# A change to a kernel

A Trainium2 kernel in raw Bass. Each change is traced through the code before it is run; then its result is given, and at the end why.

## The inputs

The reference program's inputs, by name, type and shape:

~~~text
x: float32 [4, 512, 128, 64]
L0_conv_ln_attn_g: float32 [8192]
L0_conv_ln_attn_b: float32 [8192]
L0_conv_ln_freq_g: float32 [8192]
L0_conv_ln_freq_b: float32 [8192]
L0_conv_ln_time_g: float32 [8192]
L0_conv_ln_time_b: float32 [8192]
L0_conv_Wk: float32 [8192, 64]
L0_conv_Wv: float32 [8192, 64]
L0_conv_Wr: float32 [8192, 64]
L0_conv_Wo: float32 [64, 8192]
L0_conv_w_decay: float32 [64]
L0_conv_freq_W: float32 [64, 64, 3]
L0_conv_freq_b: float32 [64]
L0_conv_time_W: float32 [8192, 1, 3]
L0_conv_time_b: float32 [8192]
L0_conv_time_ln_g: float32 [8192]
L0_conv_time_ln_b: float32 [8192]
L0_conv_ffn_W1: float32 [64, 256]
L0_conv_ffn_b1: float32 [256]
L0_conv_ffn_W2: float32 [256, 64]
L0_conv_ffn_b2: float32 [64]
L1_conv_ln_attn_g: float32 [8192]
L1_conv_ln_attn_b: float32 [8192]
L1_conv_ln_freq_g: float32 [8192]
L1_conv_ln_freq_b: float32 [8192]
L1_conv_ln_time_g: float32 [8192]
L1_conv_ln_time_b: float32 [8192]
L1_conv_Wk: float32 [8192, 64]
L1_conv_Wv: float32 [8192, 64]
L1_conv_Wr: float32 [8192, 64]
L1_conv_Wo: float32 [64, 8192]
L1_conv_w_decay: float32 [64]
L1_conv_freq_W: float32 [64, 64, 3]
L1_conv_freq_b: float32 [64]
L1_conv_time_W: float32 [8192, 1, 3]
L1_conv_time_b: float32 [8192]
L1_conv_time_ln_g: float32 [8192]
L1_conv_time_ln_b: float32 [8192]
L1_conv_ffn_W1: float32 [64, 256]
L1_conv_ffn_b1: float32 [256]
L1_conv_ffn_W2: float32 [256, 64]
L1_conv_ffn_b2: float32 [64]
~~~

## The kernel

This version passes the check below. Lines that stand in the diff are not repeated here, as marked.

~~~python
import concourse.bass as bass
from concourse import mybir
from contextlib import ExitStack
F32 = mybir.dt.float32
ALU = mybir.AluOpType
ACT = mybir.ActivationFunctionType
P = 128
LAYERS = 2
BATCH, TIME, FREQ, HID = 4, 512, 128, 64
D = FREQ * HID
STATE = 64
CH = D // P
T = 128
TPB = TIME // T
TILES = BATCH * TPB
GC = 8
NG = CH // GC
HC = GC // 2
NH = CH // HC
NU = 2 * NH
QC = 16
# ... lines 22 to 30 stand in the diff
    with ExitStack() as ctx:
        def sb(name, shape):
            return ctx.enter_context(nc.sbuf_tensor(name, shape, F32))
        def ps(name, shape):
            return ctx.enter_context(nc.psum_tensor(name, shape, F32))
        def sem(name):
            return ctx.enter_context(nc.semaphore(name))
        xt = [sb(f"xt{i}", [P, CH, T + 1]) for i in range(2)]
        to = sb("to", [P, CH + 2, T + 1])
        w_proj = sb("w_proj", [P, CH, 4 * STATE])
# ... lines 41 to 52 stand in the diff
        cols = sb("cols", [P, 8])
# ... lines 54 to 71 stand in the diff
        py = ps("py", [P, 2, 512])
        attn_ps, conv_ps = pf[:, 0], pf[:, 1]
        x_loaded = [[sem(f"x_loaded{i}_{q}") for q in range(NQ)] for i in range(2)]
# ... lines 75 to 80 stand in the diff
        proj_done = sem("proj_done")
        var_ready = sem("var_ready")
        rstd_ready = sem("rstd_ready")
        diag_ready = sem("diag_ready")
        rows_done = sem("rows_done")
        gate_in = sem("gate_in")
        gate_done = sem("gate_done")
        sr_ready = sem("sr_ready")
# ... lines 89 to 95 stand in the diff
        x1_done = sem("x1_done")
        z_ready = sem("z_ready")
        z_used = sem("z_used")
        conv_done = sem("conv_done")
        fo_done = sem("fo_done")
        x2_done = sem("x2_done")
        gram_done = sem("gram_done")
        to_done = sem("to_done")
        x3_done = sem("x3_done")
        up_done = sem("up_done")
        mid_done = sem("mid_done")
# ... lines 107 to 120 stand in the diff
                for q in range(NQ):
                    src = source[n, :, q * QC:(q + 1) * QC, :] if isinstance(n, int) else \
                        source[bass.ds(n, 1), :, q * QC:(q + 1) * QC, :].rearrange("o p c t -> p (o c) t")
                    sp.dma_start(xt[slot][:, q * QC:(q + 1) * QC, 0:T], src).then_inc(x_loaded[slot][q], 16)
            def store_x(target, slot, n, it):
                for q in range(NQ):
                    sp.wait_ge(x4_done, it * NH + (q + 1) * (QC // HC))
                    dst = target[n, :, q * QC:(q + 1) * QC, :] if isinstance(n, int) else \
                        target[bass.ds(n, 1), :, q * QC:(q + 1) * QC, :].rearrange("o p c t -> p (o c) t")
                    sp.dma_start(dst, xt[slot][:, q * QC:(q + 1) * QC, 0:T]).then_inc(stored[q], 16)
            def tile(source, target, base, slot, n, nxt):
                if not (isinstance(n, int) and n + base == 0):
                    for q in range(NQ):
                        sp.wait_ge(stored[q], (n + base) * 16)
                load_x(source, 1 - slot, nxt)
                store_x(target, slot, n, n + base)
            for layer in range(LAYERS):
                w, base = weights[layer], layer * TILES
                if layer:
# ... lines 140 to 152 stand in the diff
                    sp.dma_start(dst, src).then_inc(w_loaded, 16)
                    n += 1
                assert n == N_W_LOADS
                load_x(sources[layer], 0, 0)
                tile(sources[layer], targets[layer], base, 0, 0, 1)
                with sp.Fori(0, TILES // 2 - 1) as pair:
                    for k in range(1, 3):
                        tile(sources[layer], targets[layer], base, k % 2, pair * 2 + k, pair * 2 + (k + 1))
                tile(sources[layer], targets[layer], base, 1, TILES - 1, 0)
            for q in range(NQ):
                sp.wait_ge(stored[q], LAYERS * TILES * 16)
        @block.gpsimd
        def _(pool):
            nc.gpsimd.memset(ident[:, :], 0.0).then_inc(consts_set, 1)
            nc.gpsimd.memset(ones[:, :], 1.0).then_inc(consts_set, 1)
            nc.gpsimd.memset(stat[:, 15:16], -0.5).then_inc(consts_set, 1)
            nc.gpsimd.memset(to[:, 0, 0:T], 0.0).then_inc(consts_set, 1)
            nc.gpsimd.memset(to[:, CH + 1, 0:T], 0.0).then_inc(consts_set, 1)
            nc.gpsimd.memset(to[:, :, T:T + 1], 1.0).then_inc(consts_set, 1)
            nc.gpsimd.memset(xt[0][:, :, T:T + 1], 1.0).then_inc(consts_set, 1)
            nc.gpsimd.memset(xt[1][:, :, T:T + 1], 1.0).then_inc(consts_set, 1)
            pool.wait_ge(consts_set, 1)
# ... lines 175 to 188 stand in the diff
            def affine(dst, slot, c0, it, k, scale, bias):
                act.wait_ge(z_ready, it * (3 * NG) + (k + 1))
                for i in range(GC):
                    last = nc.scalar.activation(dst(i), z[:, slot, i, :], ACT.Identity,
                                                bias=bias[:, c0 + i:c0 + i + 1], scale=scale[:, c0 + i:c0 + i + 1])
                last.then_inc(z_used, 1)
            with act.Fori(0, LAYERS) as layer:
                act.wait_ge(w_loaded, (layer + 1) * (N_W_LOADS * 16))
# ... lines 197 to 208 stand in the diff
                        for j in (2 * s - 3, 2 * s - 2):
                            if 0 <= j < NH:
                                act.wait_ge(conv_done, it * NH + (j + 1))
                                if j >= 2:
                                    act.wait_ge(x2_done, it * NH + (j - 1))
                                nc.scalar.activation(fo[:, j % 2, :], conv_ps[:, j % 2, :], ACT.Gelu_apprx_tanh,
                                                     bias=cols[:, 0:1]).then_inc(fo_done, 1)
                    for s in range(NG):
                        affine(lambda i: to[:, 1 + GC * s + i, 0:T], s % 2, GC * s, it, NG + s, tap[:, 2], tap[:, 3])
                    for s in range(NG + 2):
                        if s < NG:
                            affine(lambda i: z[:, s % 2, i, :], s % 2, GC * s, it, 2 * NG + s, vec[:, G4], vec[:, B4])
                        if s >= 2:
                            for u in range(4 * (s - 2), 4 * (s - 1)):
                                act.wait_ge(up_done, it * NU + (u + 1))
                                if u >= 2:
# ... lines 225 to 234 stand in the diff
                def prep(ins):
                    step[0] += 1
                    ins.then_inc(prep_vec, 1)
# ... lines 238 to 344 stand in the diff
                                xh = x[:, HC * j:HC * (j + 1), 0:T]
# ... lines 346 to 359 stand in the diff
                            dve.wait_ge(z_used, it * (3 * NG) + (NG + g + 1))
                            cs = slice(GC * g, GC * (g + 1))
                            v.tensor_copy(ulast[:, cs, :], z[:, g % 2, :, T - 2:T]).then_inc(u_saved, 1)
                            tg = to[:, 1 + GC * g:1 + GC * (g + 1), :]
                            link(v.tensor_tensor(tg[:, :, 0:2], tg[:, :, 0:2], head[:, cs, :], ALU.add))
                            for back in (1, 2):
                                for i in range(GC):
                                    c = GC * g + i
                                    last = v.scalar_tensor_tensor(
                                        out=tg[:, i, back:T], in0=z[:, g % 2, i, 0:T - back],
                                        scalar=tap[:, 2 - back, c:c + 1], in1=tg[:, i, back:T],
                                        op0=ALU.mult, op1=ALU.add)
                                if back == 1:
                                    link(last)
                            last.then_inc(to_done, 1)
                    dve.wait_ge(u_saved, it * NG + NG)
                    link(v.tensor_tensor(head[:, :, 0], ulast[:, :, 0], tap[:, 0], ALU.mult))
                    link(v.tensor_tensor(head[:, :, 1], ulast[:, :, 1], tap[:, 1], ALU.mult))
# ... lines 378 to 390 stand in the diff
                            xg = x[:, GC * g:GC * (g + 1), 0:T]
                            v.tensor_tensor(xg, xg, z[:, g % 2], ALU.add).then_inc(x3_done, 1)
                        if s >= 3:
                            for j in (2 * (s - 3), 2 * (s - 3) + 1):
                                dve.wait_ge(down_done, it * NU + (2 * j + 2))
                                dve.wait_ge(x3_done, it * NG + (j // 2 + 1))
                                xh = x[:, HC * j:HC * (j + 1), 0:T]
# ... lines 398 to 461 stand in the diff
                                pe.wait_ge(z_used, it * (3 * NG) + min(HC * (j + 1) // GC + 1, NG))
                                if j >= 2:
                                    pe.wait_ge(fo_done, it * NH + (j - 1))
                                c = 1 + HC * j
                                mm(conv_ps[:, j % 2, :], w_main[:, :], to[:, c:c + HC, 0:T], start=True, stop=False)
                                mm(conv_ps[0:HID, j % 2, :], w_edge[HID:P, :], to[HID:P, c - 1:c + HC - 1, 0:T],
                                   start=False, stop=True)
                                mm(conv_ps[HID:P, j % 2, :], w_edge[0:HID, :], to[0:HID, c + 1:c + HC + 1, 0:T],
                                   start=False, stop=True).then_inc(conv_done, 1)
                        for j in (2 * (s - 2) - 3, 2 * (s - 2) - 2):
                            if 0 <= j < NH:
                                pe.wait_ge(x2_done, it * NH + (j + 1))
# ... lines 474 to 481 stand in the diff
                            pe.wait_ge(z_ready, it * (3 * NG) + (NG + 1))
# ... lines 483 to 489 stand in the diff
                            pe.wait_ge(x3_done, it * NG + (j // 2 + 1))
# ... lines 491 to 499 stand in the diff
                        if u + 1 < NU:
                            up(u + 1)
                        j, k = u // 2, u % 2
                        pe.wait_ge(mid_done, it * NU + (u + 1))
                        if k == 0 and j >= 2:
                            pe.wait_ge(x4_done, it * NH + (j - 1))
                        for par in range(2):
# ... lines 507 to 515 stand in the diff
    from concourse.bass_utils import run_bass_kernel_spmd
    nc = bacc.Bacc("TRN2", target_bir_lowering=False, num_devices=1)
    arrays = {}
    def dram(name, a):
        a = np.ascontiguousarray(a)
        arrays[name] = a
        return nc.dram_tensor(name, a.shape, F32, kind="ExternalInput").ap()
    x = np.asarray(inputs["x"]).reshape(BATCH, TPB, T, CH, P)
    x_in = dram("x_dram", x.transpose(0, 1, 4, 3, 2).reshape(TILES, P, CH, T))
    weights = []
    for layer in range(LAYERS):
        w = {k[len("L0_conv_"):]: np.asarray(a) for k, a in inputs.items() if k.startswith(f"L{layer}_conv_")}
        vecs = np.stack([w[k] for k in VECTORS] + [w["time_W"][:, 0, k] for k in range(3)])
        proj = np.concatenate([w["Wk"], w["Wv"], w["Wr"], w["Wo"].T], axis=1)
        zero = np.zeros(P, vecs.dtype)
        cols = np.stack([np.tile(w["freq_b"], 2), w["ffn_b1"][:P], w["ffn_b1"][P:], np.tile(w["ffn_b2"], 2),
                         np.tile(w["w_decay"], 2), zero, zero, zero], axis=1)
        weights.append({
            "vecs": dram(f"vecs{layer}_dram", vecs.reshape(len(vecs), CH, P).transpose(2, 0, 1)),
            "w_proj": dram(f"w_proj{layer}_dram", proj.reshape(CH, P, 4 * STATE).transpose(1, 0, 2)),
            "w_out": dram(f"w_out{layer}_dram",
                          w["Wo"].reshape(STATE, CH // 2, 2, P).transpose(2, 0, 1, 3).reshape(P, CH // 2, P)),
            "freq_w": dram(f"freq_w{layer}_dram", w["freq_W"].transpose(2, 1, 0)),
            "ffn_w1": dram(f"ffn_w1{layer}_dram", w["ffn_W1"]),
            "ffn_w2": dram(f"ffn_w2{layer}_dram", w["ffn_W2"]),
            "cols": dram(f"cols{layer}_dram", cols),
        })
    out = nc.dram_tensor("out_dram", [TILES, P, CH, T], F32, kind="ExternalOutput").ap()
    build(nc, x_in, out, weights)
    r = run_bass_kernel_spmd(nc, [arrays], core_ids=[0])
    y = r.results[0]["out_dram"].reshape(BATCH, TPB, P, CH, T)
    return np.ascontiguousarray(y.transpose(0, 1, 4, 3, 2).reshape(BATCH, TIME, FREQ, HID))
~~~

## The check

Each version is built for the chip and then run in the instruction-level simulator with its race detector on. The run must end, and the outputs must be finite and agree with the reference within bounds. A version can fail by a data race, a semaphore race, a deadlock, NaN or inf, wrong values, a read of memory that it has not written, or a refusal by the build. The simulator fills memory that was never written with NaN and refuses most reads of bytes that still belong to an earlier tile. The race detector takes semaphore waits and drains, with what follows from them, as order. Queue order serves between TensorE's matmuls and transposes, except in the row-tile case below; on another engine it does not order a compute instruction's write after an earlier compute instruction's read, whatever the distance. It also counts as data races, when nothing orders them, two engines on one PSUM bank and 32-partition quadrant, reads included; two matmuls from different row tiles of one tiling mode into one bank and quadrant; and two Pool instructions in which different Q7 cores both read or both write the same 16 partitions, the cores being counted from each operand's start partition. A wait on an engine's compute instruction covers its earlier compute instructions. Most reads of SBUF or PSUM bytes last written under another tensor's name are refused, padding included.

## Change 1, to the kernel above

~~~diff
--- before.py
+++ after.py
@@ -22,9 +22,13 @@
 NQ = CH // QC
 EPS = 1e-5
 LN_PER_TILE = 4
-PREP = 16
-CHAIN = 81
-(G1, B1, G2, B2, G3, B3, TB, G4, B4, W0, W1, W2) = range(12)
+LN_PER_LAYER = 2 + TILES * LN_PER_TILE
+PREP = 15
+CHAIN_B = 25
+CHAIN_BATCH = 1 + TPB * (56 + CHAIN_B)
+CHAIN_LAYER = CHAIN_B + BATCH * CHAIN_BATCH
+(G2, B2, G4, B4) = range(4)
+(G1, B1, G3, B3, TB, W0, W1, W2) = range(8)
 def build(nc, x_in, out, weights):
     x_mid = nc.dram_tensor("x_mid_dram", [TILES, P, CH, T], F32).ap()
     sources, targets = [x_in, x_mid], [x_mid, out]
@@ -41,12 +45,11 @@
         w_out = sb("w_out", [P, CH // 2, P])
         z = sb("z", [P, 2, GC, T])
         mid = sb("mid", [P, 2, 2, HC * T])
-        vec = sb("vec", [P, 12, CH])
+        vec = sb("vec", [P, 4, CH])
         tap = sb("tap", [P, 4, CH])
         head0 = sb("head0", [P, CH, 2])
         head = sb("head", [P, CH, 2])
-        ulast = sb("ulast", [P, CH, 2])
-        w_up = sb("w_up", [P, 4 * HID])
+        w_up = sb("w_up", [P, 2, 4 * HID])
         w_down = sb("w_down", [P, 2, HID])
         w_main = sb("w_main", [P, P])
         w_edge = sb("w_edge", [P, HID])
@@ -54,18 +57,22 @@
         ident = sb("ident", [P, P])
         ones = sb("ones", [P, P])
         diag = sb("diag", [P, 2 * T])
-        rows = sb("rows", [P, 3 * T])
+        rows = sb("rows", [P, 2 * T])
+        rows_b = sb("rows_b", [P, 3 * T])
         stat = sb("stat", [P, 16])
         proj_const = sb("proj_const", [P, 4])
         wo_sum = sb("wo_sum", [P, 1])
         gram_wo = sb("gram_wo", [STATE, 2 * STATE])
-        decay = sb("decay", [STATE, T])
         carry = sb("carry", [STATE, 1])
-        sr = sb("sr", [P, T])
+        sr = sb("sr", [P, 2 * T])
+        kv = sb("kv", [P, T])
+        states = sb("states", [STATE, T])
+        wox = sb("wox", [P, T])
+        rr = wox[0:STATE, :]
+        vlow = diag[0:STATE, 0:T]
+        ulast = rows_b[:, 2 * T:3 * T].rearrange("p (c i) -> p c i", i=2)
         fo = mid[:, 0, :, :]
-        tmp = mid[:, 1, :, :].rearrange("p a (b t) -> p (a b) t", t=T)
-        kv, rr, kvp, vlow, wox, quad, junk = (tmp[:, i, :] for i in range(7))
-        states = tmp[:, 7, :]
+        vecp = z[:, 0, 0:HC, :].rearrange("p a (b c) -> p (a b) c", c=CH)
         pa = ps("pa", [P, 512])
         pg = ps("pg", [P, 512])
         pf = ps("pf", [P, 2, 2, 512])
@@ -75,6 +82,7 @@
         stored = [sem(f"stored{q}") for q in range(NQ)]
         w_loaded = sem("w_loaded")
         consts_set = sem("consts_set")
+        zeros_set = sem("zeros_set")
         prep_vec = sem("prep_vec")
         prep_act = sem("prep_act")
         prep_mm = sem("prep_mm")
@@ -89,7 +97,6 @@
         gsr_done = sem("gsr_done")
         quad_ready = sem("quad_ready")
         sums_done = sem("sums_done")
-        prep_batch = sem("prep_batch")
         u_saved = sem("u_saved")
         chain = sem("chain")
         attn_done = sem("attn_done")
@@ -107,14 +114,11 @@
         down_done = sem("down_done")
         x4_done = sem("x4_done")
         block = ctx.enter_context(nc.Block())
-        N_W_LOADS = 16
-        def tile_loop(eng, body, per_batch=None):
+        N_W_LOADS = 17
+        def tile_loop(eng, body):
             with eng.Fori(0, BATCH) as b:
-                if per_batch is not None:
-                    per_batch(b)
-                with eng.Fori(0, TPB // 2) as pair:
-                    for slot in range(2):
-                        body(slot, b * (TPB // 2) + pair, b)
+                for k in range(TPB):
+                    body(k, b * TPB + k, b)
         @block.sync
         def _(sp):
             def load_x(source, slot, n):
@@ -140,13 +144,14 @@
                     for q in range(NQ):
                         sp.wait_ge(stored[q], base * 16)
                     sp.wait_ge(proj_done, layer * (TILES + 1))
+                    sp.wait_ge(diag_ready, layer * LN_PER_LAYER)
                 n = 0
                 for dst, src in [
-                    (vec[:, :, :], w["vecs"]), (cols[:, :], w["cols"]),
+                    (vec[:, :, :], w["vecs"][:, 0:4]), (vecp, w["vecs"][:, 4:12]), (cols[:, :], w["cols"]),
                     (w_main[0:HID, 0:HID], w["freq_w"][1]), (w_main[HID:P, HID:P], w["freq_w"][1]),
                     (w_main[HID:P, 0:HID], w["freq_w"][2]), (w_main[0:HID, HID:P], w["freq_w"][0]),
                     (w_edge[HID:P, :], w["freq_w"][0]), (w_edge[0:HID, :], w["freq_w"][2]),
-                    (w_up[0:HID, :], w["ffn_w1"]), (w_up[HID:P, :], w["ffn_w1"]),
+                    (w_up[0:HID, 0, :], w["ffn_w1"]), (w_up[HID:P, 1, :], w["ffn_w1"]),
                     (w_down[:, :, :], w["ffn_w2"].rearrange("(k p) n -> p k n", p=P)),
                     (w_out[:, :, :], w["w_out"]),
                 ] + [(w_proj[:, q * QC:(q + 1) * QC, :], w["w_proj"][:, q * QC:(q + 1) * QC, :]) for q in range(NQ)]:
@@ -175,14 +180,14 @@
             nc.gpsimd.affine_select(out=ident[:, :], in_=ident[:, :], compare_op=ALU.not_equal, fill=1.0,
                                     base=0, pattern=[[-1, P]], channel_multiplier=1).then_inc(consts_set, 1)
             with pool.Fori(0, LAYERS) as layer:
-                def tile(slot, m, b):
-                    n = 2 * m + slot
-                    it = layer * TILES + n
+                def rstd(number):
+                    pool.wait_ge(var_ready, number)
+                    nc.gpsimd.tensor_tensor(stat[:, 6:7], stat[:, 5:6], stat[:, 15:16], ALU.pow).then_inc(rstd_ready, 1)
+                for ln in range(2):
+                    rstd(layer * LN_PER_LAYER + (ln + 1))
+                with pool.Fori(0, TILES) as n:
                     for ln in range(LN_PER_TILE):
-                        pool.wait_ge(var_ready, it * LN_PER_TILE + (ln + 1))
-                        nc.gpsimd.tensor_tensor(stat[:, 6:7], stat[:, 5:6], stat[:, 15:16],
-                                                ALU.pow).then_inc(rstd_ready, 1)
-                tile_loop(pool, tile)
+                        rstd(layer * LN_PER_LAYER + n * LN_PER_TILE + (2 + ln + 1))
         N_CONSTS = 9
         @block.scalar
         def _(act):
@@ -197,12 +202,12 @@
                 nc.scalar.activation(cols[0:STATE, 5:6], cols[0:STATE, 4:5], ACT.Exp).then_inc(prep_act, 1)
                 act.wait_ge(prep_act, layer * 2 + 1)
                 nc.scalar.activation(cols[0:STATE, 6:7], cols[0:STATE, 5:6], ACT.Exp, scale=-1.0).then_inc(prep_act, 1)
-                def tile(slot, m, b):
-                    n = 2 * m + slot
+                def gate(ib):
+                    act.wait_ge(gate_in, ib + 1)
+                    nc.scalar.activation(rr, rr, ACT.Tanh, scale=0.5).then_inc(gate_done, 1)
+                gate(layer * (TILES + 1))
+                def tile(k, n, b):
                     it = layer * TILES + n
-                    act.wait_ge(gate_in, it + 1)
-                    nc.scalar.activation(rr[0:STATE, :], rr[0:STATE, :], ACT.Tanh,
-                                         scale=0.5).then_inc(gate_done, 1)
                     for s in range(NG + 2):
                         if s < NG:
                             affine(lambda i: to[:, 1 + GC * s + i, 0:T], s % 2, GC * s, it, s, vec[:, G2], vec[:, B2])
@@ -225,10 +230,17 @@
                                     act.wait_ge(down_done, it * NU + (u - 1))
                                 nc.scalar.activation(mid[:, u % 2], pf[:, u % 2], ACT.Gelu_apprx_tanh,
                                                      bias=cols[:, 1 + u % 2:2 + u % 2]).then_inc(mid_done, 1)
+                        if s == 4:
+                            gate(layer * (TILES + 1) + n + 1)
                 tile_loop(act, tile)
         @block.vector
         def _(dve):
             v = nc.vector
+            B_STEPS = (2, 3, 5, 6, 7, 8)
+            v.memset(w_up[HID:P, 0, :], 0.0).then_inc(zeros_set, 1)
+            v.memset(w_up[0:HID, 1, :], 0.0).then_inc(zeros_set, 1)
+            v.memset(sr[:, :], 0.0).then_inc(zeros_set, 1)
+            dve.wait_ge(zeros_set, 3)
             dve.wait_ge(consts_set, N_CONSTS)
             with dve.Fori(0, LAYERS) as layer:
                 step = [0]
@@ -238,107 +250,133 @@
                     if step[0] < PREP:
                         dve.wait_ge(prep_vec, layer * PREP + step[0])
                 dve.wait_ge(prep_act, layer * 2 + 2)
-                prep(v.tensor_scalar(decay[:, :], ones[0:STATE, :], cols[0:STATE, 6:7], None, ALU.mult))
                 dve.wait_ge(prep_mm, layer * 2 + 1)
                 prep(v.tensor_copy(proj_const[:, 0:2], pg[:, 0:2]))
                 for m in range(2):
                     prep(v.tensor_copy(gram_wo[:, m * STATE:(m + 1) * STATE], pg[0:STATE, 64:64 + STATE]))
                 prep(v.tensor_tensor(w_proj[:, :, 0:3 * STATE], w_proj[:, :, 0:3 * STATE],
-                                     vec[:, G1].unsqueeze(2).to_broadcast([P, CH, 3 * STATE]), ALU.mult))
+                                     vecp[:, G1].unsqueeze(2).to_broadcast([P, CH, 3 * STATE]), ALU.mult))
                 dve.wait_ge(prep_mm, layer * 2 + 2)
                 prep(v.tensor_scalar(proj_const[:, 2:4], pg[:, 2:4], -1.0, None, ALU.mult))
                 prep(v.tensor_copy(wo_sum[STATE:P, :], pg[STATE:P, 3:4]))
                 for k in range(3):
-                    prep(v.tensor_tensor(tap[:, k], vec[:, G3], vec[:, W0 + k], ALU.mult))
-                prep(v.tensor_tensor(tap[:, 3], vec[:, W0], vec[:, W1], ALU.add))
-                prep(v.scalar_tensor_tensor(out=head0[:, :, 0], in0=tap[:, 3], scalar=-1.0, in1=vec[:, B3],
+                    prep(v.tensor_tensor(tap[:, k], vecp[:, G3], vecp[:, W0 + k], ALU.mult))
+                prep(v.tensor_tensor(tap[:, 3], vecp[:, W0], vecp[:, W1], ALU.add))
+                prep(v.scalar_tensor_tensor(out=head0[:, :, 0], in0=tap[:, 3], scalar=-1.0, in1=vecp[:, B3],
                                             op0=ALU.mult, op1=ALU.mult))
-                prep(v.scalar_tensor_tensor(out=head0[:, :, 1], in0=vec[:, W0], scalar=-1.0, in1=vec[:, B3],
+                prep(v.scalar_tensor_tensor(out=head0[:, :, 1], in0=vecp[:, W0], scalar=-1.0, in1=vecp[:, B3],
                                             op0=ALU.mult, op1=ALU.mult))
-                prep(v.tensor_tensor(tap[:, 3], tap[:, 3], vec[:, W2], ALU.add))
-                prep(v.tensor_tensor(tap[:, 3], tap[:, 3], vec[:, B3], ALU.mult))
-                prep(v.tensor_tensor(tap[:, 3], tap[:, 3], vec[:, TB], ALU.add))
+                prep(v.tensor_tensor(tap[:, 3], tap[:, 3], vecp[:, W2], ALU.add))
+                prep(v.tensor_tensor(tap[:, 3], tap[:, 3], vecp[:, B3], ALU.mult))
+                prep(v.tensor_tensor(tap[:, 3], tap[:, 3], vecp[:, TB], ALU.add))
                 assert step[0] == PREP
-                def new_batch(b):
-                    dve.wait_ge(prep_vec, (layer + 1) * PREP)
-                    v.memset(carry[:, :], 0.0).then_inc(prep_batch, 1)
-                    v.tensor_copy(head[:, :, :], head0[:, :, :]).then_inc(prep_batch, 1)
-                def tile(slot, m, b):
-                    n = 2 * m + slot
+                MEAN, SQ, NVAR, VAR, RSTD = 0, 1, 4, 5, 6
+                def chain_from(start, n_chain):
+                    def link(ins, wait=True):
+                        n_chain[0] += 1
+                        ins.then_inc(chain, 1)
+                        if wait:
+                            dve.wait_ge(chain, start + n_chain[0])
+                    return link
+                def gram_stats(link, bank, at):
+                    link(v.scalar_tensor_tensor(out=bank[:, at:at + T], in0=bank[:, at:at + T], scalar=1.0 / D,
+                                                in1=ident[:, :], op0=ALU.mult, op1=ALU.mult,
+                                                accum_out=stat[:, SQ:SQ + 1]))
+                    link(v.tensor_scalar(stat[:, MEAN:MEAN + 1], bank[:, at + T:at + T + 1], 1.0 / D, None, ALU.mult))
+                def stats_to_diag(link, ln):
+                    link(v.scalar_tensor_tensor(out=stat[:, NVAR:NVAR + 1], in0=stat[:, MEAN:MEAN + 1],
+                                                scalar=stat[:, MEAN:MEAN + 1], in1=stat[:, SQ:SQ + 1],
+                                                op0=ALU.mult, op1=ALU.subtract))
+                    link(v.tensor_scalar(stat[:, NVAR:NVAR + 1], stat[:, NVAR:NVAR + 1], -1.0, 0.0, ALU.mult, ALU.max))
+                    v.tensor_scalar(stat[:, VAR:VAR + 1], stat[:, NVAR:NVAR + 1], EPS, None,
+                                    ALU.add).then_inc(var_ready, 1)
+                    link(v.tensor_scalar(diag[:, T:2 * T], ident[:, :], stat[:, MEAN:MEAN + 1], None, ALU.mult))
+                    dve.wait_ge(rstd_ready, ln + 1)
+                    v.tensor_scalar(diag[:, 0:T], ident[:, :], stat[:, RSTD:RSTD + 1], None,
+                                    ALU.mult).then_inc(diag_ready, 1)
+                def take_rows(link, ln, dst, wait=True):
+                    dve.wait_ge(rows_done, ln + 1)
+                    link(v.tensor_copy(dst, pg[:, 2 * T:4 * T]), wait)
+                def b_segments(link, ib, ln, first):
+                    def stats_of_x():
+                        dve.wait_ge(proj_done, ib + 1)
+                        gram_stats(link, pa, 2 * T)
+                        stats_to_diag(link, ln)
+                    def project_and_scan():
+                        take_rows(link, ln, rows_b[:, 0:2 * T])
+                        mean_rstd = rows_b[:, 2 * T:3 * T]
+                        link(v.tensor_tensor(mean_rstd, rows_b[:, 0:T], rows_b[:, T:2 * T], ALU.mult))
+                        link(v.tensor_tensor(rr, pa[0:STATE, T:2 * T], rows_b[0:STATE, 0:T], ALU.mult))
+                        link(v.scalar_tensor_tensor(out=rr, in0=mean_rstd[0:STATE, :],
+                                                    scalar=proj_const[0:STATE, 3:4], in1=rr,
+                                                    op0=ALU.mult, op1=ALU.add))
+                        v.tensor_scalar(rr, rr, proj_const[0:STATE, 1:2], None, ALU.add).then_inc(gate_in, 1)
+                        link(v.tensor_tensor(kv[:, :], pa[:, 0:T], rows_b[:, 0:T], ALU.mult))
+                        link(v.scalar_tensor_tensor(out=kv[:, :], in0=mean_rstd, scalar=proj_const[:, 2:3],
+                                                    in1=kv[:, :], op0=ALU.mult, op1=ALU.add))
+                        link(v.tensor_scalar(kv[:, :], kv[:, :], proj_const[:, 0:1], None, ALU.add))
+                        link(v.tensor_copy(vlow, kv[STATE:P, :]))
+                        link(v.tensor_tensor(vlow, kv[0:STATE, :], vlow, ALU.mult))
+                        if first:
+                            link(v.memset(carry[:, :], 0.0))
+                        else:
+                            link(v.tensor_copy(carry[:, :], states[:, T - 1:T]))
+                        link(v.tensor_tensor_scan(states[:, :], cols[0:STATE, 6:7].to_broadcast([STATE, T]),
+                                                  vlow, carry[:, 0:1], ALU.mult, ALU.add))
+                        link(v.tensor_scalar(wox[STATE:P, :], pa[STATE:P, T:2 * T], 2.0, None, ALU.mult))
+                    def gated_state():
+                        dve.wait_ge(gate_done, ib + 1)
+                        link(v.tensor_scalar(rr, rr, 0.5, 0.5, ALU.mult, ALU.add))
+                        v.tensor_tensor(sr[0:STATE, 0:T], rr, states[:, :], ALU.mult).then_inc(sr_ready, 1)
+                        v.tensor_tensor(sr[STATE:P, T:2 * T], rr, states[:, :], ALU.mult).then_inc(sr_ready, 1)
+                    def quadratic():
+                        dve.wait_ge(gsr_done, ib + 1)
+                        link(v.tensor_tensor(wox[STATE:P, :], pg[STATE:P, 0:T], wox[STATE:P, :], ALU.add))
+                        v.tensor_tensor(wox[STATE:P, :], wox[STATE:P, :], sr[STATE:P, T:2 * T],
+                                        ALU.mult).then_inc(quad_ready, 1)
+                    def stats_of_x1():
+                        dve.wait_ge(sums_done, ib + 1)
+                        for at in range(2):
+                            link(v.scalar_tensor_tensor(out=stat[:, at:at + 1], in0=pg[:, T + at:T + at + 1],
+                                                        scalar=1.0 / D, in1=stat[:, at:at + 1],
+                                                        op0=ALU.mult, op1=ALU.add))
+                        stats_to_diag(link, ln + 1)
+                    def rows_of_x1():
+                        take_rows(link, ln + 1, rows_b[:, 0:2 * T], False)
+                    return [stats_of_x, project_and_scan, gated_state, quadratic, stats_of_x1, rows_of_x1]
+                dve.wait_ge(prep_vec, (layer + 1) * PREP)
+                steps = [0]
+                for segment in b_segments(chain_from(layer * CHAIN_LAYER, steps), layer * (TILES + 1),
+                                          layer * LN_PER_LAYER, True):
+                    segment()
+                assert steps[0] == CHAIN_B, steps[0]
+                batch_steps = [0]
+                def tile(k, n, b):
+                    slot = k % 2
                     it = layer * TILES + n
                     x = xt[slot]
-                    n_chain = [0]
-                    def link(ins):
-                        n_chain[0] += 1
-                        ins.then_inc(chain, 1)
-                        dve.wait_ge(chain, it * CHAIN + n_chain[0])
-                    MEAN, SQ, NVAR, VAR, RSTD = 0, 1, 4, 5, 6
-                    def gram_stats(bank, at):
-                        link(v.scalar_tensor_tensor(out=junk, in0=bank[:, at:at + T], scalar=1.0 / D, in1=ident[:, :],
-                                                    op0=ALU.mult, op1=ALU.mult, accum_out=stat[:, SQ:SQ + 1]))
-                        link(v.tensor_scalar(stat[:, MEAN:MEAN + 1], bank[:, at + T:at + T + 1], 1.0 / D, None, ALU.mult))
-                    def rows_from_stats(ln):
-                        link(v.scalar_tensor_tensor(out=stat[:, NVAR:NVAR + 1], in0=stat[:, MEAN:MEAN + 1],
-                                                    scalar=stat[:, MEAN:MEAN + 1], in1=stat[:, SQ:SQ + 1],
-                                                    op0=ALU.mult, op1=ALU.subtract))
-                        link(v.tensor_scalar(stat[:, NVAR:NVAR + 1], stat[:, NVAR:NVAR + 1], -1.0, 0.0, ALU.mult, ALU.max))
-                        v.tensor_scalar(stat[:, VAR:VAR + 1], stat[:, NVAR:NVAR + 1], EPS, None,
-                                        ALU.add).then_inc(var_ready, 1)
-                        link(v.tensor_scalar(diag[:, T:2 * T], ident[:, :], stat[:, MEAN:MEAN + 1], None, ALU.mult))
-                        dve.wait_ge(rstd_ready, it * LN_PER_TILE + (ln + 1))
-                        v.tensor_scalar(diag[:, 0:T], ident[:, :], stat[:, RSTD:RSTD + 1], None,
-                                        ALU.mult).then_inc(diag_ready, 1)
-                        dve.wait_ge(rows_done, it * LN_PER_TILE + (ln + 1))
-                        link(v.tensor_copy(rows[:, 0:2 * T], pg[:, 2 * T:4 * T]))
-                    dve.wait_ge(prep_batch, layer * (2 * BATCH) + b * 2 + 2)
-                    dve.wait_ge(proj_done, layer * (TILES + 1) + n + 1)
-                    gram_stats(pa, 2 * T)
-                    rows_from_stats(0)
-                    link(v.tensor_tensor(rows[:, 2 * T:3 * T], rows[:, 0:T], rows[:, T:2 * T], ALU.mult))
-                    link(v.tensor_tensor(rr[0:STATE, :], pa[0:STATE, T:2 * T], rows[0:STATE, 0:T], ALU.mult))
-                    link(v.scalar_tensor_tensor(out=rr[0:STATE, :], in0=rows[0:STATE, 2 * T:3 * T],
-                                                scalar=proj_const[0:STATE, 3:4], in1=rr[0:STATE, :],
-                                                op0=ALU.mult, op1=ALU.add))
-                    v.tensor_scalar(rr[0:STATE, :], rr[0:STATE, :], proj_const[0:STATE, 1:2], None,
-                                    ALU.add).then_inc(gate_in, 1)
-                    link(v.tensor_tensor(kv, pa[:, 0:T], rows[:, 0:T], ALU.mult))
-                    link(v.scalar_tensor_tensor(out=kv, in0=rows[:, 2 * T:3 * T], scalar=proj_const[:, 2:3], in1=kv,
-                                                op0=ALU.mult, op1=ALU.add))
-                    link(v.tensor_scalar(kv, kv, proj_const[:, 0:1], None, ALU.add))
-                    link(v.tensor_copy(vlow[0:STATE, :], kv[STATE:P, :]))
-                    link(v.tensor_tensor(kvp[0:STATE, :], kv[0:STATE, :], vlow[0:STATE, :], ALU.mult))
-                    link(v.tensor_tensor_scan(states[0:STATE, :], decay[:, :], kvp[0:STATE, :], carry[:, 0:1],
-                                              ALU.mult, ALU.add))
-                    link(v.tensor_copy(carry[:, :], states[0:STATE, T - 1:T]))
-                    link(v.tensor_scalar(wox[STATE:P, :], pa[STATE:P, T:2 * T], 2.0, None, ALU.mult))
-                    dve.wait_ge(gate_done, it + 1)
-                    link(v.tensor_scalar(rr[0:STATE, :], rr[0:STATE, :], 0.5, 0.5, ALU.mult, ALU.add))
-                    v.tensor_tensor(sr[0:STATE, :], rr[0:STATE, :], states[0:STATE, :], ALU.mult).then_inc(sr_ready, 1)
-                    v.tensor_tensor(sr[STATE:P, :], rr[0:STATE, :], states[0:STATE, :], ALU.mult).then_inc(sr_ready, 1)
-                    dve.wait_ge(gsr_done, it + 1)
-                    link(v.tensor_tensor(quad[STATE:P, :], pg[STATE:P, 0:T], wox[STATE:P, :], ALU.add))
-                    v.tensor_tensor(quad[STATE:P, :], quad[STATE:P, :], sr[STATE:P, :], ALU.mult).then_inc(quad_ready, 1)
-                    dve.wait_ge(sums_done, it + 1)
-                    for at in range(2):
-                        link(v.scalar_tensor_tensor(out=stat[:, at:at + 1], in0=pg[:, T + at:T + at + 1], scalar=1.0 / D,
-                                                    in1=stat[:, at:at + 1], op0=ALU.mult, op1=ALU.add))
-                    rows_from_stats(1)
-                    rstd_row = rows[:, 0:T].unsqueeze(1).to_broadcast([P, GC, T])
-                    mean_row = rows[:, T:2 * T].unsqueeze(1).to_broadcast([P, GC, T])
-                    def normalise(src, s):
-                        link(v.tensor_tensor(z[:, s % 2], src, mean_row, ALU.subtract))
-                        v.tensor_tensor(z[:, s % 2], z[:, s % 2], rstd_row, ALU.mult).then_inc(z_ready, 1)
+                    ln = layer * LN_PER_LAYER + n * LN_PER_TILE + 2
+                    if k == 0:
+                        batch_steps[0] = 0
+                    link = chain_from(layer * CHAIN_LAYER + b * CHAIN_BATCH + CHAIN_B, batch_steps)
+                    dve.wait_ge(chain, layer * CHAIN_LAYER + b * CHAIN_BATCH + CHAIN_B + batch_steps[0])
+                    if k == 0:
+                        link(v.tensor_copy(head[:, :, :], head0[:, :, :]))
+                    def row(r, at):
+                        return r[:, at * T:(at + 1) * T].unsqueeze(1).to_broadcast([P, GC, T])
+                    def normalise(src, s, r):
+                        link(v.tensor_tensor(z[:, s % 2], src, row(r, 1), ALU.subtract))
+                        v.tensor_tensor(z[:, s % 2], z[:, s % 2], row(r, 0), ALU.mult).then_inc(z_ready, 1)
                     for s in range(NG + 3):
                         if s < NG:
                             xg = x[:, GC * s:GC * (s + 1), 0:T]
                             dve.wait_ge(attn_done, it * NG + (s + 1))
-                            xp = xg.rearrange("p (c a) t -> p a c t", a=2)
-                            v.tensor_tensor(xp, xp, attn_ps.rearrange("p a (c t) -> p a c t", t=T),
+                            v.tensor_tensor(xg, xg, attn_ps.rearrange("p a (c t) -> p (a c) t", t=T),
                                             ALU.add).then_inc(x1_done, 1)
                             dve.wait_ge(x1_done, it * NG + (s + 1))
                             if s >= 2:
                                 dve.wait_ge(z_used, it * (3 * NG) + (s - 1))
-                            normalise(xg, s)
+                            normalise(xg, s, rows_b)
                         for j in (2 * (s - 1) - 3, 2 * (s - 1) - 2):
                             if 0 <= j < NH:
                                 dve.wait_ge(fo_done, it * NH + (j + 1))
@@ -346,14 +384,15 @@
                                 v.tensor_tensor(xh, xh, fo[:, j % 2].rearrange("p (c t) -> p c t", t=T),
                                                 ALU.add).then_inc(x2_done, 1)
                     dve.wait_ge(gram_done, it * 2 + 1)
-                    gram_stats(pg, 0)
-                    rows_from_stats(2)
+                    gram_stats(link, pg, 0)
+                    stats_to_diag(link, ln)
+                    take_rows(link, ln, rows[:, :])
                     for s in range(NG + 1):
                         if s < NG:
                             dve.wait_ge(z_used, it * (3 * NG) + (NG + s - 1))
                             if s >= 2:
                                 dve.wait_ge(to_done, it * NG + (s - 1))
-                            normalise(x[:, GC * s:GC * (s + 1), 0:T], s)
+                            normalise(x[:, GC * s:GC * (s + 1), 0:T], s, rows)
                         if s >= 1:
                             g = s - 1
                             dve.wait_ge(z_ready, it * (3 * NG) + (NG + g + 1))
@@ -378,13 +417,15 @@
                     link(v.tensor_tensor(head[:, :, 0], head[:, :, 0], head[:, :, 1], ALU.add))
                     link(v.tensor_tensor(head[:, :, 1], ulast[:, :, 1], tap[:, 0], ALU.mult))
                     dve.wait_ge(gram_done, it * 2 + 2)
-                    gram_stats(pg, 0)
-                    rows_from_stats(3)
+                    gram_stats(link, pg, 0)
+                    stats_to_diag(link, ln + 1)
+                    take_rows(link, ln + 1, rows[:, :])
+                    b_next = b_segments(link, layer * (TILES + 1) + n + 1, ln + 2, k == TPB - 1)
                     for s in range(NG + 3):
                         if s < NG:
                             if s >= 2:
                                 dve.wait_ge(x3_done, it * NG + (s - 1))
-                            normalise(to[:, 1 + GC * s:1 + GC * (s + 1), 0:T], s)
+                            normalise(to[:, 1 + GC * s:1 + GC * (s + 1), 0:T], s, rows)
                         if 1 <= s <= NG:
                             g = s - 1
                             dve.wait_ge(z_used, it * (3 * NG) + (2 * NG + g + 1))
@@ -398,64 +439,74 @@
                                 v.scalar_tensor_tensor(out=xh, in0=py[:, j % 2].rearrange("p (c t) -> p c t", t=T),
                                                        scalar=cols[:, 3:4], in1=xh,
                                                        op0=ALU.add, op1=ALU.add).then_inc(x4_done, 1)
-                    assert n_chain[0] == CHAIN, n_chain[0]
-                tile_loop(dve, tile, new_batch)
+                        if s in B_STEPS:
+                            b_next[B_STEPS.index(s)]()
+                    assert k < TPB - 1 or batch_steps[0] == CHAIN_BATCH, batch_steps[0]
+                tile_loop(dve, tile)
         @block.tensor
         def _(pe):
             mm = nc.tensor.matmul
+            B_GROUPS = (1, 4, 5, 6)
             def gram(bank, at, x, c, first, last, **more):
                 return mm(bank[:, at:at + T + 1], x[:, c, 0:T], x[:, c, :], start=first, stop=last, **more)
-            def project(slot, loads):
+            def project(slot, loads, chunks):
                 x = xt[slot]
-                for c in range(CH):
+                for c in chunks:
                     if c % QC == 0:
-                        pe.wait_ge(x_loaded[slot][c // QC], loads * 16)
+                        pe.wait_ge(x_loaded[slot][c // QC], loads)
                     stop = c == CH - 1
                     mm(pa[:, 0:T], w_proj[:, c, 0:P], x[:, c, 0:T], start=c == 0, stop=stop, skip_group_check=True)
                     mm(pa[:, T:2 * T], w_proj[:, c, P:2 * P], x[:, c, 0:T], start=False, stop=stop, skip_group_check=True)
                     last = gram(pa, 2 * T, x, c, False, stop, skip_group_check=True)
-                last.then_inc(proj_done, 1)
+                    if stop:
+                        last.then_inc(proj_done, 1)
+            def broadcast_rows(ln):
+                pe.wait_ge(diag_ready, ln + 1)
+                mm(pg[:, 2 * T:4 * T], ones[:, :], diag[:, :], start=True, stop=True).then_inc(rows_done, 1)
+            def b_segments(ib, ln):
+                def gram_times_state():
+                    pe.wait_ge(sr_ready, ib * 2 + 2)
+                    mm(pg[:, 0:T], gram_wo[:, :], sr[0:STATE, 0:T], start=True, stop=True).then_inc(gsr_done, 1)
+                def sums():
+                    pe.wait_ge(quad_ready, ib + 1)
+                    mm(pg[:, T:T + 1], sr[STATE:P, T:2 * T], wo_sum[STATE:P, :], start=True, stop=True)
+                    mm(pg[:, T + 1:T + 2], wox[STATE:P, :], ones[STATE:P, 0:1], start=True,
+                       stop=True).then_inc(sums_done, 1)
+                return [lambda: broadcast_rows(ln), gram_times_state, sums, lambda: broadcast_rows(ln + 1)]
             pe.wait_ge(consts_set, N_CONSTS)
+            pe.wait_ge(zeros_set, 3)
             with pe.Fori(0, LAYERS) as layer:
                 pe.wait_ge(w_loaded, (layer + 1) * (N_W_LOADS * 16))
                 for m in range(2):
                     for c in range(CH):
-                        mm(pg[:, m:m + 1], w_proj[:, c, m * P:(m + 1) * P], vec[:, B1, c:c + 1],
+                        mm(pg[:, m:m + 1], w_proj[:, c, m * P:(m + 1) * P], vecp[:, B1, c:c + 1],
                            start=c == 0, stop=c == CH - 1)
                 for c in range(CH):
                     last = mm(pg[0:STATE, 64:64 + STATE], w_proj[:, c, 3 * STATE:], w_proj[:, c, 3 * STATE:],
                               start=c == 0, stop=c == CH - 1)
                 last.then_inc(prep_mm, 1)
-                pe.wait_ge(prep_vec, layer * PREP + 5)
+                pe.wait_ge(prep_vec, layer * PREP + 4)
                 for m in range(2):
                     for c in range(CH):
                         last = mm(pg[:, 2 + m:3 + m], w_proj[:, c, m * P:(m + 1) * P], ones[:, 0:1],
                                   start=c == 0, stop=c == CH - 1)
                 last.then_inc(prep_mm, 1)
-                project(0, layer * (TILES // 2 + 1) + 1)
-                def tile(slot, m, b):
-                    n = 2 * m + slot
+                project(0, (layer * (TILES // 2 + 1) + 1) * 16, range(CH))
+                for segment in b_segments(layer * (TILES + 1), layer * LN_PER_LAYER):
+                    segment()
+                def tile(k, n, b):
+                    slot = k % 2
                     it = layer * TILES + n
                     x = xt[slot]
-                    def broadcast_rows(ln):
-                        pe.wait_ge(diag_ready, it * LN_PER_TILE + (ln + 1))
-                        mm(pg[:, 2 * T:4 * T], ones[:, :], diag[:, :], start=True, stop=True).then_inc(rows_done, 1)
-                    broadcast_rows(0)
-                    pe.wait_ge(sr_ready, it * 2 + 2)
-                    mm(pg[:, 0:T], gram_wo[:, :], sr[0:STATE, :], start=True, stop=True).then_inc(gsr_done, 1)
-                    pe.wait_ge(quad_ready, it + 1)
-                    mm(pg[:, T:T + 1], sr[STATE:P, :], wo_sum[STATE:P, :], start=True, stop=True)
-                    mm(pg[:, T + 1:T + 2], quad[STATE:P, :], ones[STATE:P, 0:1], start=True,
-                       stop=True).then_inc(sums_done, 1)
-                    broadcast_rows(1)
+                    ln = layer * LN_PER_LAYER + n * LN_PER_TILE + 2
+                    loads = (layer * (TILES // 2 + slot) + b * (TPB // 2) + (k // 2 + 1 + slot)) * 16
                     for s in range(NG + 4):
                         if s < NG:
                             if s >= 1:
                                 pe.wait_ge(x1_done, it * NG + s)
-                            for i in range(GC):
-                                c, half = GC * s + i, slice(STATE * (i % 2), STATE * (i % 2 + 1))
-                                last = mm(attn_ps[:, i % 2, (i // 2) * T:(i // 2 + 1) * T],
-                                          w_out[half, c // 2, :], sr[half, :], start=True, stop=True)
+                            for i in range(GC // 2):
+                                last = mm(attn_ps[:, i // 2, (i % 2) * 2 * T:(i % 2 + 1) * 2 * T],
+                                          w_out[:, GC * s // 2 + i, :], sr[:, :], start=True, stop=True)
                             last.then_inc(attn_done, 1)
                         for j in (2 * s - 3, 2 * s - 2):
                             if 0 <= j < NH:
@@ -474,8 +525,9 @@
                                 for c in range(HC * j, HC * (j + 1)):
                                     last = gram(pg, 0, x, c, c == 0, c == CH - 1)
                     last.then_inc(gram_done, 1)
-                    project(1 - slot, layer * (TILES // 2 + slot) + m + (1 + slot))
-                    broadcast_rows(2)
+                    project(1 - slot, loads, range(0, QC))
+                    broadcast_rows(ln)
+                    project(1 - slot, loads, range(QC, CH - QC // 2))
                     for g in range(NG):
                         pe.wait_ge(to_done, it * NG + (g + 1))
                         if g == 0:
@@ -483,7 +535,9 @@
                         for c in range(GC * g, GC * (g + 1)):
                             last = gram(pg, 0, to, 1 + c, c == 0, c == CH - 1)
                     last.then_inc(gram_done, 1)
-                    broadcast_rows(3)
+                    project(1 - slot, loads, range(CH - QC // 2, CH))
+                    broadcast_rows(ln + 1)
+                    b_next = b_segments(layer * (TILES + 1) + n + 1, ln + 2)
                     def up(u):
                         j, k = u // 2, u % 2
                         if k == 0:
@@ -491,9 +545,8 @@
                         if u >= 2:
                             pe.wait_ge(mid_done, it * NU + (u - 1))
                         for par in range(2):
-                            half = slice(HID * par, HID * (par + 1))
-                            last = mm(pf[:, u % 2, par, :], w_up[half, k * P:(k + 1) * P],
-                                      x[half, HC * j:HC * (j + 1), 0:T], start=True, stop=True)
+                            last = mm(pf[:, u % 2, par, :], w_up[:, par, k * P:(k + 1) * P],
+                                      x[:, HC * j:HC * (j + 1), 0:T], start=True, stop=True)
                         last.then_inc(up_done, 1)
                     up(0)
                     for u in range(NU):
@@ -507,9 +560,11 @@
                             last = mm(py[HID * par:HID * (par + 1), j % 2, :], w_down[:, k, :], mid[:, u % 2, par, :],
                                       start=k == 0, stop=k == 1)
                         last.then_inc(down_done, 1)
+                        if u % 4 == 3 and u // 4 in B_GROUPS:
+                            b_next[B_GROUPS.index(u // 4)]()
                 tile_loop(pe, tile)
-VECTORS = ["ln_attn_g", "ln_attn_b", "ln_freq_g", "ln_freq_b", "ln_time_g", "ln_time_b", "time_b",
-           "time_ln_g", "time_ln_b"]
+VECTORS = ["ln_freq_g", "ln_freq_b", "time_ln_g", "time_ln_b",
+           "ln_attn_g", "ln_attn_b", "ln_time_g", "ln_time_b", "time_b"]
 def kernel(**inputs):
     import numpy as np
     import concourse.bacc as bacc
~~~

### Trace

1. The diff in order.
   - Constants: LN_PER_LAYER=66, PREP=15, CHAIN_B=25, CHAIN_BATCH=325, CHAIN_LAYER=1325; vector indices split into `vec` (4) and `vecp` (8).
   - Buffers: `vec` shrinks; `w_up` becomes [P,2,256]; `sr` becomes [P,256]; new `rows_b`, `kv`, `states`, `wox`. `rr`, `vlow`, `ulast`, `vecp` become views of `wox`, `diag`, `rows_b`, `z`. `decay` and the `tmp` views of `mid` go.
   - Semaphores: `zeros_set` added, `prep_batch` removed; N_W_LOADS=17.
   - `tile_loop` unrolls four tiles per batch.
   - Sync: an added `diag_ready` wait, and the load list.
   - Pool: two rstd steps before the tiles, four per tile.
   - ACT: the gate moves to `s == 4` for the next tile.
   - DVE: zero memsets, prep, and the attention front part as six segments at s = 2,3,5,6,7,8 of the previous tile; `gram_stats` writes its product back into PSUM.
   - PE: block-diagonal `sr`, full-K `up`, split `project`, four segments after u = 7,19,23,27.

2. Counts. The load list has 13 entries plus NQ=4, so 17. Prep: 1+2+1+1+1+3+1+2+3 = 15; the w_proj scaling is step 4, matching PE's `layer * PREP + 4`. Segment links: 5+12+1+1+5+1 = 25. A tile: 24 from normalise, 12 from two statistics, 16 in the tap loop, 4 for head = 56. A batch: 1+4·81 = 325. All asserts hold.

3. Do the LN numbers agree? Layer 0 start uses diag_ready 1 and 2. Tile 0 has ln=2, waiting for 3, 4, then 5, 6 for tile 1's front; tile 15 ends at 66. Pool runs rstd(1), rstd(2), then n·4+3 through n·4+6, last 66. Gates: the initial one waits gate_in 1, tile 0 waits 2, tile 15 waits 17, and layer 1 starts at 18. These agree.

4. Loads on PE. Tile 0 (slot 0) projects slot 1 at count 1; tile 1 projects slot 0 at 0+0+2 = 2; tile 15 (b=3,k=3) at 6+1+2 = 9, the extra load. Layer 1 begins slot 0 at 10. The ranges 0–16, 16–56, 56–64 meet c = 0,16,32,48, so every quarter is waited for.

5. Can the interleave deadlock? DVE s=3 waits `rows_done`, issued after PE u=7. PE reaches that through up(8), needing x3_done 3 (g=2, earlier in s=3), x4_done 2 (j=0,1 in s=3) and mid_done 8 (ACT s=3, after DVE's normalise 3). Gate: ACT s=4 follows normalise 4 and u=8..11; DVE wants it at s=5, after its x4 j=5 has already required down_done 12. Segment s=6 wants PE after u=19: up(20) needs x3_done 6 (g=5, s=6) and x4_done 8 (j=7, s=6). At s=7: x3_done 7, x4_done 10, both from s=7. At s=8: x3_done 8, x4_done 12, both from s=8. In each case the producer stands above the waiting segment, so no cycle appears.

6. Does `vlow` in `diag[0:STATE, 0:T]` collide with PE's read of `diag`? `take_rows` waits `rows_done` first, and the next rstd diagonal rewrites all of 0:T after the scan was linked. `ulast` in rows_b columns 256..383: `mean_rstd` readers are linked before the next tile begins, and head's reads of `ulast` are linked before s=3 rewrites it. Same tensor names underneath.

7. `vecp` occupies z slot 0: 4·128 = 8·64 floats. PE's B1 read ends at `prep_mm`, which DVE waits for; DVE's own reads end at `dve.wait_ge(prep_vec, (layer + 1) * PREP)`, before z is normalised. At layer 1 the DMA follows `stored`, hence the last x4_done, hence every x3 read of z. The new wait `diag_ready` 66 also covers the scan's read of `cols`, and sums.

8. The unwaited link: `take_rows(link, ln + 1, rows_b[:, 0:2 * T], False)`. Do rows_b readers or pg writers outrun it? The next tile opens with `dve.wait_ge(chain, ...)` at exactly the accumulated count: 25 for tile 0, 25+82 for tile 1, 25+325 for batch 1. That also covers x3 g=7, so z slot 1 may be rewritten. On the layer edge PE writes pg only after w_loaded, which follows x4_done j=15 at s=10, later than s=8 on DVE. This closes it.

9. PSUM. PE's first attention write to `pf[:,0]` in the next tile has no fresh wait at s=0, but u=30,31 waited for mid_done 32, so ACT's reads have ended; sr_ready was waited for after u=19. `pa` is written again only after PE's sr_ready wait, beyond DVE's last `pa` read in s=3. DVE's in-place product into `pa` or `pg` is fp32, takes one PSUM input, and falls between gram completion and diag_ready; PE meanwhile uses other banks. The Trainium skill's PSUM page says VectorE writes leave the written bits alone; the next project or gram starts with start=True, so the leftovers are overwritten. K=64 matmuls on rows 0 and 64 into pg are separated by quad_ready.

10. Block-diagonal values. `sr` is zeroed under zeros_set 3, which PE waits for; only the blocks [0:64,0:T] and [64:128,T:2T] are rewritten. For i in 0..3 the result column block is chunk 2i+par, and `p a (c t) -> p (a c) t` gives 4(i//2)+2(i%2)+par, the same. The zero halves of `w_up` are [64:128,0] and [0:64,1]; DMA fills the others. Carry: k=0..2 copies states' last column, k=3 clears for the new batch. The scan's `cols` broadcast has both tensors starting in quadrant 0. Vector order: freq and time_ln pairs first, then G1,B1,G3,B3,TB,W0..W2 as indexed.

11. Space per partition in bytes: xt 66048, to 34056, w_proj 65536, w_out 16384, z 8192, mid 8192 make 198408. vec 1024, tap 1024, heads 1024, w_up 2048, w_down 512, w_main 512, w_edge 256, cols 32 reach 204840. ident and ones 1024, diag 1024, rows 1024, rows_b 1536 reach 209448. The small ones 64+16+4+512+4 reach 210048; sr 1024, kv, states, wox 1536 give 212608. The Trainium skill's SBUF page leaves about 208 KiB, so at most a few hundred bytes remain, and rounding small tensors to 32 bytes adds about 100.

12. Same-engine write after read on `stat`: MEAN and SQ set at s=2 survive until s=7, since no other statistics run between; Pool's column 6 rewrite follows var_ready, later on DVE than the diagonal that read it. `sr` is rewritten at s=5, after attn_done and the earlier sums_done.

13. Forecast: a pass. The riskiest access is the unwaited rows_b copy out of pg, closed by the chain wait at tile start and, across layers, by x4_done through w_loaded. The tight space sum is the main remaining doubt.

Verdict before the run: it passes the check (chance of passing: 83 in 100).

### Result

The version passed the check.

## Why change 1 passed

A near version failed with a data race:

~~~text
RaceCondition: Serialization hazard (Pool instruction with Q7 core 4 writing SBUF partitions 64-79 then Pool instruction with Q7 core 0 writing SBUF partitions 64-79): the earlier instruction is Pool instruction #12 and engine Pool is only synchronized with Pool instructions through #4 when the current instruction issues; two Q7 cores both reading, or both writing, the same 16 SBUF partitions at the same time can corrupt data and hang the Pool engine (seen on trn2 hardware). Make the Pool engine wait for the earlier instruction's completion before it issues the current one.
Earlier instruction:
[cut]
~~~

From that version to this one (the hunks that bear on the fault; 6 others are left out):

~~~diff
--- before.py
+++ after.py
@@ -176,7 +177,4 @@
             nc.gpsimd.memset(xt[0][:, :, T:T + 1], 1.0).then_inc(consts_set, 1)
             nc.gpsimd.memset(xt[1][:, :, T:T + 1], 1.0).then_inc(consts_set, 1)
-            nc.gpsimd.memset(w_up[HID:P, 0, :], 0.0).then_inc(consts_set, 1)
-            nc.gpsimd.memset(w_up[0:HID, 1, :], 0.0).then_inc(consts_set, 1)
-            nc.gpsimd.memset(sr[:, :], 0.0).then_inc(consts_set, 1)
             pool.wait_ge(consts_set, 1)
             nc.gpsimd.affine_select(out=ident[:, :], in_=ident[:, :], compare_op=ALU.not_equal, fill=1.0,
@@ -240,4 +238,8 @@
             v = nc.vector
             B_STEPS = (2, 3, 5, 6, 7, 8)
+            v.memset(w_up[HID:P, 0, :], 0.0).then_inc(zeros_set, 1)
+            v.memset(w_up[0:HID, 1, :], 0.0).then_inc(zeros_set, 1)
+            v.memset(sr[:, :], 0.0).then_inc(zeros_set, 1)
+            dve.wait_ge(zeros_set, 3)
             dve.wait_ge(consts_set, N_CONSTS)
             with dve.Fori(0, LAYERS) as layer:
@@ -471,4 +475,5 @@
                 return [lambda: broadcast_rows(ln), gram_times_state, sums, lambda: broadcast_rows(ln + 1)]
             pe.wait_ge(consts_set, N_CONSTS)
+            pe.wait_ge(zeros_set, 3)
             with pe.Fori(0, LAYERS) as layer:
                 pe.wait_ge(w_loaded, (layer + 1) * (N_W_LOADS * 16))
~~~

It holds because no Pool operand printed in this version starts anywhere but partition 0. The Pool block has the `ident`, `ones`, `stat`, `to` and `xt` memsets, the `affine_select` on `ident` and the `rstd` power on `stat`. Counted from that start, each Q7 core writes the same 16 partitions every time.

The place most likely to break is the zeroing of `w_up[HID:P, 0, :]`, which starts at partition 64. The near version issued it on Pool, straight after full-height memsets with no wait between. The message says core 4 wrote partitions 64-79, as for an operand starting at 0, then core 0 wrote the same partitions, as for one starting at 64. The message as printed, cut after `Earlier instruction:`, does not name the pair; the likely one is `nc.gpsimd.memset(xt[1][:, :, T:T + 1], 1.0)` and the `w_up[HID:P, 0, :]` memset.

This version issues the zeroing as `v.memset(...)` on the Vector engine, where no Q7 core runs. `dve.wait_ge(zeros_set, 3)` and `pe.wait_ge(zeros_set, 3)` order the zeros before `sr` is rewritten and before PE reads `sr` or `w_up`.

The deciding rule, that two cores must not write the same 16 partitions unordered, comes from the message and the check.

On a chip. No chip run of this version is shown, and a pass in the simulator leaves that open.

The trace in hindsight. The forecast was right. The recount agrees: 17 loads, 15 preps, 25 links per front part, 325 per batch, 66 statistics per layer, and 212608 bytes, just under the limit of about 208 KiB.

Step 10 comes nearest to the deciding place: it closes the order of the zeros for PE through `zeros_set`. No step counts Q7 cores on Pool or says why the engine of the memsets matters, so the risk that broke the near version was left unexamined. Steps 5 and 8 close the other real risks, the interleave and the unwaited copy.

The rounding in step 11 was an estimate about the allocator; the result settles that the build finds room.

To carry over. When a change adds memsets of partial partition ranges, check their engine: on Pool, count the Q7 cores from each operand's start partition against neighbouring Pool instructions with no wait between. If they go to another engine, check that each consumer waits for them.
